# A change to a kernel

A Trainium2 kernel in Tile for eight cores. Each change is traced through the code before it is run; then its result is given, and at the end why.

## The inputs

From the reference program:

~~~python
kernel_name = 'mk_perceiver_d1_seqx_r8_1e314c'
~~~

The reference program's inputs, by name, type and shape, before any split over the cores:

~~~text
x: bfloat16 [1, 128, 512]
ctx_4096: bfloat16 [1, 2048, 512]
L0_xattn_Wq: bfloat16 [512, 512]
L0_xattn_Wk: bfloat16 [512, 128]
L0_xattn_Wv: bfloat16 [512, 128]
L0_xattn_Wo: bfloat16 [512, 512]
L0_attn_in_proj_w: bfloat16 [18560, 512]
L0_attn_conv_w: bfloat16 [10240, 1, 4]
L0_attn_conv_b: bfloat16 [10240]
L0_attn_dt_bias: bfloat16 [128]
L0_attn_D: bfloat16 [128]
L0_attn_norm_w: bfloat16 [8192]
L0_attn_out_proj_w: bfloat16 [512, 8192]
L0_ffn_W_gate: bfloat16 [512, 8]
L0_ffn_b_gate: bfloat16 [8]
L0_ffn_W_e: bfloat16 [8, 512, 512]
L0_ffn_b_e: bfloat16 [8, 512]
~~~

## The kernel

This version passes the check below.

~~~python
import concourse.bass as bass
from concourse import mybir
DT = mybir.dt
BF = DT.bfloat16
F32 = DT.float32
A = mybir.ActivationFunctionType
ALU = mybir.AluOpType
X = mybir.AxisListType.X
C8 = ("core_a", "core_b", "hbm")
G = [list(range(8))]
SAFE = 1.0
def input_shard_spec():
    return {
        "ctx_4096": (None, C8, None),
        "L0_xattn_Wq": (None, C8),
        "L0_attn_dt_bias": (C8,),
        "L0_attn_D": (C8,),
        "L0_attn_norm_w": (C8,),
        "L0_attn_out_proj_w": (None, C8),
        "L0_ffn_W_e": (None, None, C8),
        "L0_ffn_b_e": (None, C8),
    }
def kernel(tc, ins, outs):
    with tc.sbuf_pool(name="sb", bufs=1) as sb, tc.psum_pool(name="ps", bufs=1) as ps:
        with tc.manual_schedule():
            body(tc, ins, outs, sb, ps)
def body(tc, ins, outs, sb, ps):
    nc = tc.nc
    V, S, P, T = nc.vector, nc.scalar, nc.gpsimd, nc.tensor
    out = outs[0]
    def after(inst, on, why):
        tc.add_manual_dep(
            inst.ins,
            on.ins.name,
            mybir.DependencyInfo(mybir.DependencyClass.Sync, mybir.DependencyReason.DATA),
            reason=why,
        )
    def tile(name, shape, dtype=BF):
        return sb.tile(shape, dtype, name=name)
    def bank(b, name, shape, dtype=F32):
        return ps.tile(list(shape), dtype, name=name, offset=b * 2048)
    tcount = [0]
    def pt_(name, shape=(128, 1024), dtype=BF):
        tcount[0] += 1
        return bank(4 + tcount[0] % 2, name, shape, dtype)
    ctx = tile("ctx", [128, 2, 512])
    wk = tile("wk", [128, 4, 128])
    wv = tile("wv", [128, 4, 128])
    xs = tile("x", [128, 512])
    wq = tile("wq", [128, 4, 64])
    wo = tile("wo", [128, 4, 512])
    ctx_rows = ins["ctx_4096"][0].rearrange("(a p) d -> p a d", p=128)
    nc.sync.dma_start(out=ctx[:, 0, :], in_=ctx_rows[:, 0, :])
    nc.scalar.dma_start(out=ctx[:, 1, :], in_=ctx_rows[:, 1, :])
    nc.sync.dma_start(out=xs[:], in_=ins["x"][0])
    S.preload_act_table_set("natural_log_exp_and_others")
    nc.scalar.dma_start(out=wk[:], in_=ins["L0_xattn_Wk"].rearrange("(p a) d -> p a d", a=4))
    nc.scalar.dma_start(out=wv[:], in_=ins["L0_xattn_Wv"].rearrange("(p a) d -> p a d", a=4))
    nc.scalar.dma_start(out=wq[:], in_=ins["L0_xattn_Wq"].rearrange("(p a) d -> p a d", a=4))
    pid = nc.sync.partition_id()
    inw = ins["L0_attn_in_proj_w"]
    winx = tile("winx", [128, 8, 512])
    wing = tile("wing", [128, 8, 512])
    winbc = tile("winbc", [128, 2, 512])
    wdt = tile("wdt", [128, 512])
    cwr = tile("cwr", [10, 512])
    cbr = tile("cbr", [128, 1280])
    smr = tile("smr", [128, 32])
    nwr = tile("nwr", [128, 128])
    wop = tile("wop", [128, 4, 1024])
    we = tile("we", [128, 8, 4, 64])
    wg = tile("wg", [128, 4, 8])
    ber = tile("ber", [1, 512])
    bgr = tile("bgr", [1, 8])
    x_rows = inw[8192:16384].rearrange("(g i p) d -> g p i d", g=8, i=8)
    g_rows = inw[0:8192].rearrange("(g i p) d -> g p i d", g=8, i=8)
    bc_rows = inw[16384:18432].rearrange("(b g p) d -> g p b d", b=2, g=8)
    dt_rows = inw[18432:18560].rearrange("(g h) d -> g h d", g=8)
    cw_ = ins["L0_attn_conv_w"]
    cb_ = ins["L0_attn_conv_b"]
    opw = ins["L0_attn_out_proj_w"].rearrange("(b p) c -> p b c", p=128)
    def load(dst, src):
        return nc.sync.dma_start(out=dst, in_=src)
    def load_rows(dst, rows, i0, n):
        return load(dst[:, i0 : i0 + n, :], rows[bass.ds(pid, 1), :, i0 : i0 + n, :][0])
    load_rows(winx, x_rows, 0, 4)
    load(cwr[0:8, :], cw_[0:8192].rearrange("(g i p) o k -> g i (p o k)", g=8, i=8)[bass.ds(pid, 1)][0])
    load(cwr[8:10, :], cw_[8192:10240].rearrange("(b g p) o k -> g b (p o k)", b=2, g=8)[bass.ds(pid, 1)][0])
    load_rows(winx, x_rows, 4, 4)
    junk = tile("junk", [128, 512])
    ident = tile("ident", [128, 128])
    identf = tile("identf", [128, 128], F32)
    tri = tile("tri", [128, 128])
    strict = tile("strict", [128, 128])
    onesf = tile("onesf", [128, 128], F32)
    ones = tile("ones", [128, 128])
    epsc = tile("epsc", [128, 1], F32)
    sel = tile("sel", [128, 16])
    diagD = tile("diagD", [128, 16, 128])
    vsnd = tile("vsnd", [128, 2, 8, 18])
    ksnd = tile("ksnd", [128, 258])
    blk = tile("blk", [128, 16])
    nblk = tile("nblk", [128, 4, 16])
    part = tile("part", [128, 514])
    hid = tile("hid", [128, 128], F32)
    negA = tile("negA", [128, 16], F32)
    xpre = tile("xpre", [128, 10, 131])
    kall = tile("kall", [128, 258])
    q_e = tile("q_e", [128, 512])
    q_o = tile("q_o", [128, 512])
    q16 = q_e[0:16, :].rearrange("p (r q) -> p r q", r=4)
    blk8 = tile("blk8", [128, 8], F32)
    me = tile("me", [128, 1], F32)
    mo = tile("mo", [128, 1], F32)
    V.memset(ones[:], 1.0)
    V.memset(junk[:], 0.0)
    V.memset(onesf[:], 1.0)
    V.memset(epsc[:], 1e-5)
    V.memset(vsnd[:, :, :, 16:18], 1.0)
    V.memset(ksnd[:, 257:258], 0.0)
    P.affine_select(ident[:], ones[:], [[-1, 128]], ALU.is_equal, 0.0, base=0, channel_multiplier=1)
    P.affine_select(tri[:], ones[:], [[1, 128]], ALU.is_ge, 0.0, base=0, channel_multiplier=-1)
    P.affine_select(strict[:], ones[:], [[-1, 128]], ALU.is_gt, 0.0, base=0, channel_multiplier=1)
    P.affine_select(identf[:], onesf[:], [[-1, 128]], ALU.is_equal, 0.0, base=0, channel_multiplier=1)
    P.iota(hid[:], [[-1, 128]], base=-1, channel_multiplier=0, allow_small_or_imprecise_dtypes=True)
    pidp = nc.gpsimd.partition_id()
    pidv = nc.vector.partition_id()
    P.tensor_copy(negA[:], hid[:, bass.ds(pidp * 16, 16)])
    P.tensor_copy(sel[:], ident[:, bass.ds(pidp * 16, 16)])
    P.memset(xpre[:, :, 0:3], 0.0)
    P.memset(cbr[:], 0.0)
    P.memset(smr[:], 0.0)
    P.memset(nwr[:], 0.0)
    P.memset(wdt[:], 0.0)
    V.tensor_reduce(blk[:], ident[:].rearrange("p (r i) -> p i r", i=16), axis=X, op=ALU.max)
    V.tensor_reduce(blk8[:], ident[:].rearrange("p (r i) -> p r i", i=16), axis=X, op=ALU.max)
    V.tensor_reduce(me[:], blk8[:, 0::2], axis=X, op=ALU.max)
    V.tensor_reduce(mo[:], blk8[:, 1::2], axis=X, op=ALU.max)
    P.tensor_scalar(
        nblk[:], blk[:].unsqueeze(1).to_broadcast([128, 4, 16]), -1.0 / 512, 0.0, op0=ALU.mult, op1=ALU.add
    )
    P.memset(part[:, 512:514], 0.0)
    def warm(n):
        jp = bank(7, "jp", [128, 128])
        for _ in range(n):
            T.matmul(jp[:], junk[:, 0:128], junk[:, 0:128], start=True, stop=True)
    warm(16)
    ctxT = tile("ctxT", [128, 4, 256])
    cps = [pt_("ctp"), pt_("ctp")]
    for r in range(2):
        for a in range(4):
            T.transpose(
                cps[a // 2][:, (a % 2) * 256 + r * 128 : (a % 2) * 256 + r * 128 + 128], ctx[:, r, a::4], ident[:]
            )
    st0 = tile("st0", [128, 6], F32)
    mv0 = tile("mv0", [128, 2], F32)
    rs0 = tile("rs0", [128, 1], F32)
    xcb = tile("xcb", [128, 512])
    V.bn_stats(st0[:], xs[:])
    S.copy(ctxT[:, 0:2, :].rearrange("p a k -> p (a k)"), cps[0][:, 0:512])
    V.tensor_copy(ctxT[:, 2:4, :].rearrange("p a k -> p (a k)"), cps[1][:, 0:512])
    warm(5)
    V.bn_aggr(mv0[:], st0[:])
    S.activation(rs0[:], mv0[:, 1:2], A.Ln, bias=epsc[:])
    S.activation(rs0[:], rs0[:], A.Exp, scale=-0.5)
    V.tensor_scalar(xcb[:], xs[:], mv0[:, 0:1], None, op0=ALU.subtract)
    kp = bank(0, "kp", [128, 256])[:]
    vp = bank(2, "vp", [128, 256])[:]
    for a in range(4):
        T.matmul(kp, wk[:, a, :], ctxT[:, a, :], start=a == 0, stop=a == 3)
    xp_ = pt_("xnp")
    for a in range(4):
        T.transpose(xp_[:, a * 128 : a * 128 + 128], xcb[:, a::4], ident[:])
    for r in range(2):
        for a in range(4):
            T.matmul(
                vp[:, r * 128 : r * 128 + 128],
                ctxT[:, a, r * 128 : r * 128 + 128],
                wv[:, a, :],
                start=a == 0,
                stop=a == 3,
            )
    V.tensor_reduce(ksnd[:, 256:257], kp, axis=X, op=ALU.max, apply_absolute_value=True)
    xcT = tile("xcT", [128, 4, 128])
    S.copy(xcT[:].rearrange("p a k -> p (a k)"), xp_[:, 0:512])
    S.copy(ksnd[:, 0:256], kp)
    gate_in = V.tensor_copy(vsnd[:, :, :, 0:16], vp.rearrange("p (r s d) -> p r s d", r=2, s=8))
    v16 = tile("v16", [128, 8, 2, 18])
    with tc.collective(replica_groups=G, shared_outs=[kall[:], v16[:]], sems=2) as cc:
        cc.remote_dma_broadcast_einops(kall[:], ksnd[:], remote_sem=cc.sems[0], rearrange="R (S p) f -> S (R p) f")
        cc.remote_dma_broadcast_einops(v16[:], vsnd[:], remote_sem=cc.sems[1], rearrange="R p a S d -> S p R a d")
        kv_trig = cc.last_trigger
        cc.wait_inc(cc.sems[0], 16, acquire=[kall[:]])
        cc.wait_inc(cc.sems[1], 16, acquire=[v16[:]])
    after(load_rows(winbc, bc_rows, 0, 2), gate_in, "behind the k/v exchange")
    load_rows(wing, g_rows, 0, 4)
    load(smr[0:1, 0:16], ins["L0_attn_dt_bias"][:].unsqueeze(0))
    load(smr[0:1, 16:32], ins["L0_attn_D"][:].unsqueeze(0))
    load(nwr[0:8, :], ins["L0_attn_norm_w"].rearrange("(i p) -> i p", p=128))
    load(wdt[0:16, :], dt_rows[bass.ds(pid, 1)][0])
    load_rows(wing, g_rows, 4, 4)
    load(wo[:], ins["L0_xattn_Wo"].rearrange("(a p) d -> p a d", p=128))
    load(cbr[0:1, 0:1024], cb_[0:8192].rearrange("(g c) -> g c", g=8)[bass.ds(pid, 1)])
    load(
        cbr[0:1, 1024:1280].rearrange("o (b c) -> o b c", b=2),
        cb_[8192:10240].rearrange("(b g c) -> g b c", b=2, g=8)[bass.ds(pid, 1)],
    )
    load(wop[:, :, 0:512], opw[:, :, 0:512])
    load(wop[:, :, 512:1024], opw[:, :, 512:1024])
    wxT = tile("wxT", [128, 8, 4, 128])
    wgT = tile("wgT", [128, 8, 4, 128])
    wbcT = tile("wbcT", [128, 2, 4, 128])
    wdtT = tile("wdtT", [128, 4, 16])
    woT = tile("woT", [128, 8, 514])
    wsum = tile("wsum", [128, 8], F32)
    woc = tile("woc", [128, 4, 512])
    nw = tile("nw", [128, 8], F32)
    smb = tile("smb", [128, 32], F32)
    diagw = tile("diagw", [128, 10, 4, 128])
    wjk = tile("wjk", [128, 512])
    wjv = tile("wjv", [128, 512])
    pcount = [0]
    def piece(name, shape=(128, 1024), dtype=BF):
        pcount[0] += 1
        return bank(6 + pcount[0] % 2, name, shape, dtype)
    def tr_rows(src, dst, i0, evac=True):
        tp = piece("wtp")
        for i in range(2):
            for a in range(4):
                o = (i * 4 + a) * 128
                T.transpose(tp[:, o : o + 128], src[:, i0 + i, a * 128 : a * 128 + 128], ident[:])
        if evac:
            V.tensor_copy(dst[:, i0 : i0 + 2].rearrange("p i a c -> p (i a c)"), tp[:])
        return tp
    def tr_small():
        tdt = bank(1, "tdt", (128, 104), F32)
        for a in range(4):
            T.matmul(tdt[:, a * 16 : a * 16 + 16], wdt[:, a * 128 : a * 128 + 128], ident[:, 0:16], start=True, stop=True)
        T.matmul(tdt[:, 64:72], nwr[:], ident[:, 0:8], start=True, stop=True)
        T.matmul(tdt[:, 72:104], ones[:], smr[:], start=True, stop=True)
        V.tensor_copy(wdtT[:].rearrange("p a h -> p (a h)"), tdt[:, 0:64])
        V.tensor_copy(nw[:], tdt[:, 64:72])
        V.tensor_copy(smb[:], tdt[:, 72:104])
    def wop_evac(c, tp, eng):
        if eng == "V":
            V.tensor_scalar(
                woT[:, c, 0:512], tp, nw[:, c : c + 1], 0.0, op0=ALU.mult, op1=ALU.add, accum_out=wsum[:, c : c + 1]
            )
        else:
            S.activation(woT[:, c, 0:512], tp, A.Copy, scale=nw[:, c : c + 1], accum_out=wsum[:, c : c + 1])
    def tr_wop(ci0, eng, bk, later=False, first=8):
        tp = bank(bk, "otp", (128, 2, 512), BF)
        def tr(n0, n1):
            for n in range(n0, n1):
                i, b = n // 4, n % 4
                T.transpose(
                    tp[:, i, b * 128 : b * 128 + 128],
                    wop[:, b, (ci0 + i) * 128 : (ci0 + i) * 128 + 128],
                    ident[:],
                )
        tr(0, first)
        def evac(i):
            wop_evac(ci0 + i, tp[:, i, :], eng[i])
        if first < 8:
            return evac, lambda: tr(first, 8)
        if later:
            return evac
        evac(0)
        evac(1)
    def diag(i):
        P.tensor_tensor(
            diagw[:, i],
            ident[:].unsqueeze(1).to_broadcast([128, 4, 128]),
            cw[:, :, i : i + 1].to_broadcast([128, 4, 128]),
            op=ALU.mult,
        )
    def wo_mean(a):
        V.tensor_scalar(
            wjv[:], wo[:, a, :], -1.0 / 512, 0.0, op0=ALU.mult, op1=ALU.add, accum_out=wom[:, a : a + 1]
        )
    def woc_(eng, a):
        eng.tensor_scalar(woc[:, a, :], wo[:, a, :], 1.0, wom[:, a : a + 1], op0=ALU.mult, op1=ALU.add)
    qp = [bank(1 + 2 * h, "qp", [128, 32]) for h in range(2)]
    for h in range(2):
        for a in range(4):
            T.matmul(qp[h][:], xcT[:, a, :], wq[:, a, h * 32 : h * 32 + 32], start=a == 0, stop=a == 3)
    qrep = tile("qrep", [128, 4, 8, 16])
    rs4 = tile("rs4", [128, 1], F32)
    cw = tile("cw", [128, 4, 10], F32)
    V.tensor_scalar(rs4[:], rs0[:], 0.25, None, op0=ALU.mult)
    def q_in(h):
        return qp[h][:].rearrange("p (r d) -> p r d", r=2).unsqueeze(2).to_broadcast([128, 2, 8, 16])
    V.tensor_scalar(qrep[:, 0:2], q_in(0), rs4[:, 0:1], None, op0=ALU.mult)
    S.activation(qrep[:, 2:4], q_in(1), A.Copy, scale=rs4[:, 0:1])
    wth = [bank((4, 6)[i], "wth", [128, 512], BF) for i in range(2)]
    for i in range(2):
        for a in range(4):
            T.transpose(wth[i][:, a * 128 : a * 128 + 128], winx[:, i, a * 128 : a * 128 + 128], ident[:])
    qt0 = [bank(h, "qt0", [128, 256], BF) for h in range(2)]
    def q_tr(dst, r):
        T.transpose(dst, qrep[:, r].rearrange("p s d -> p (s d)"), ident[:])
    for r in range(4):
        q_tr(qt0[r // 2][:, r % 2 * 128 : r % 2 * 128 + 128], r)
    qt1 = bank(6, "qt1", [128, 512], BF)
    for r in range(4):
        q_tr(qt1[:, r * 128 : r * 128 + 128], r)
    cwp = bank(5, "cwp", [128, 4, 10], BF)
    for j in range(4):
        T.transpose(cwp[:, j, :], cwr[:, j::4], ident[0:10, 0:10])
    wt2 = piece("wtp")
    def tr_2(i):
        for a in range(4):
            o = (i * 4 + a) * 128
            T.transpose(wt2[:, o : o + 128], winx[:, 2 + i, a * 128 : a * 128 + 128], ident[:])
    tr_2(0)
    mq = tile("mq", [128, 1], F32)
    mk = tile("mk", [128, 8], F32)
    bmax = tile("bmax", [128, 1], F32)
    flag = tile("flag", [1, 1], DT.int32)
    wom = tile("wom", [128, 4], F32)
    V.tensor_copy(wxT[:, 1].rearrange("p a c -> p (a c)"), wth[1][:])
    V.tensor_tensor(mk[:], blk8[:], kall[:, 256:257].to_broadcast([128, 8]), op=ALU.mult)
    S.activation(q_e[:, 0:256], qt0[0][:], A.Copy, scale=me[:, 0:1])
    V.tensor_scalar(q_e[:, 256:512], qt0[1][:], me[:, 0:1], None, op0=ALU.mult)
    S.copy(wxT[:, 0].rearrange("p a c -> p (a c)"), wth[0][:])
    V.tensor_copy(cw[:], cwp[:])
    for i in (8, 9, 0, 1, 2, 3):
        diag(i)
    groups = ((0, 0), (1, 0), (1, 1), (0, 1))
    sps = []
    def group(n):
        u, a = groups[n]
        q = q_e if u == 0 else q_o
        for e in (2 * n, 2 * n + 1):
            sps.append(bank(((e + 1) % 3) * 2, "sp", [128, 2, 512]))
        for i in range(4):
            rows = slice(32 * i, 32 * i + 32)
            T.matmul(
                sps[2 * n + i // 2][:, i % 2, :],
                kall[rows, a * 128 : a * 128 + 128],
                q[rows, :],
                start=True,
                stop=True,
            )
    def expo(sp, scale):
        pt = sb.tile([128, 2, 512], BF, name="pt", tag="pt", bufs=8)
        S.activation(
            pt[:].rearrange("p a q -> p (a q)"), sp[:].rearrange("p a q -> p (a q)"), A.Exp, scale=scale
        )
        return pt
    def pv(n, pt, blocks):
        for x in range(2):
            for r in range(4):
                T.matmul(
                    o_ps[:, r, :],
                    pt[:, x, r * 128 : r * 128 + 128],
                    v16[:, blocks[x][0], blocks[x][1], 0:17],
                    start=(n == 0 and x == 0 and r == 0),
                    stop=(n == 7 and x == 1),
                    skip_group_check=True,
                )
    group(0)
    tr_2(1)
    V.tensor_reduce(mq[:], qt1[:], axis=X, op=ALU.max, apply_absolute_value=True)
    V.tensor_scalar(q_o[:], qt1[:], mo[:, 0:1], None, op0=ALU.mult)
    bp = bank(1, "bp", [128, 8])
    def pv_(e):
        u, a = groups[e // 2]
        pv(e, pts[e], [(4 * (e % 2) + 2 * x + u, a) for x in range(2)])
    pts = []
    def ex(e):
        pts.append(expo(sps[e], 1.0))
    ex(0)
    T.matmul(bp[:], mq[:].to_broadcast([128, 128]), mk[:], start=True, stop=True)
    V.tensor_reduce(bmax[:], bp[:], axis=X, op=ALU.max)
    V.tensor_copy(wxT[:, 2:4].rearrange("p i a c -> p (i a c)"), wt2[:])
    tr_rows(winx, wxT, 4)
    V.tensor_scalar(flag[:], bmax[0:1, :], SAFE, None, op0=ALU.is_gt)
    group(1)
    ex(1)
    tr_rows(winx, wxT, 6)
    tr_rows(winbc, wbcT, 0)
    ex(2)
    group(2)
    tr_rows(wing, wgT, 0)
    ex(3)
    rv = nc.values_load(flag[0:1, 0:1], min_val=0, max_val=1)
    tr_rows(wing, wgT, 2)
    ex(4)
    group(3)
    tr_rows(wing, wgT, 4)
    ex(5)
    wo_mean(0)
    wo_mean(1)
    tr_rows(wing, wgT, 6)
    o_ps = bank(0, "o_ps", [128, 4, 17])
    tr_small()
    diag(4)
    woc_(P, 0)
    woc_(P, 1)
    ex(6)
    for e in range(6):
        pv_(e)
    ex(7)
    pv_(6)
    pv_(7)
    with tc.If(rv > 0):
        k17 = tile("k17", [17, 8, 256])
        q17 = tile("q17", [17, 512])
        nm = tile("nm", [128, 4, 17])
        mx = tile("mx", [128, 2], F32)
        V.memset(k17[:], 1.0)
        for hf in range(2):
            kf = bank(2 + hf * 2, "kf", [16, 4, 256])
            for i in range(4):
                R = hf * 4 + i
                T.matmul(kf[:, i, :], ident[:, R * 16 : R * 16 + 16], kall[:, 0:256], start=True, stop=True)
            V.tensor_copy(k17[0:16, hf * 4 : hf * 4 + 4, :], kf[:])
        V.memset(q17[:], 0.0)
        V.tensor_copy(q17[0:16, :], q_e[0:16, :])
        V.memset(nm[:], 0.0)
        for r in range(4):
            for hf in range(2):
                sp = bank(2 + hf * 2, "sp", [128, 2, 512])
                for i in range(2):
                    jj = hf * 4 + i * 2
                    T.matmul(
                        sp[:, i, :].rearrange("p (a k) -> p a k", a=2),
                        q16[:, r, :],
                        k17[0:16, jj : jj + 2, :],
                        start=True,
                        stop=True,
                    )
                V.tensor_reduce(mx[:, hf : hf + 1], sp[:].rearrange("p a q -> p (a q)"), axis=X, op=ALU.max)
            V.tensor_scalar(nm[:, r, 16:17], mx[:, 0:1], mx[:, 1:2], -1.0, op0=ALU.max, op1=ALU.mult)
            qm = bank(1, "qm", [17, 128])[:]
            T.matmul(qm, nm[:, r, :], ident[:], start=True, stop=True)
            V.tensor_tensor(
                q17[:, r * 128 : r * 128 + 128], q17[:, r * 128 : r * 128 + 128], qm, op=ALU.add
            )
        oT = bank(1, "oT", [17, 512])
        for j in range(8):
            sp = bank(2 + (j % 2) * 2, "sp", [128, 2, 512])
            for a in range(2):
                T.matmul(sp[:, a, :], k17[:, j, a * 128 : a * 128 + 128], q17[:], start=True, stop=True)
            pt = expo(sp, 1.0)
            for a in range(2):
                T.matmul(oT[:], v16[:, j, a, 0:17], pt[:, a, :], start=j + a == 0, stop=j + a == 8)
        oTs = tile("oTs", [17, 512], F32)
        V.tensor_copy(oTs[:], oT[:])
        for r in range(4):
            T.matmul(
                o_ps[:, r, :], oTs[:, r * 128 : r * 128 + 128], identf[0:17, 0:17], start=True, stop=True,
                skip_group_check=True,
            )
    attn_snd = tile("attn_snd", [128, 64])
    rl = tile("rl", [128, 4], F32)
    V.reciprocal(rl[:], o_ps[:, :, 16])
    V.tensor_tensor(
        attn_snd[:].rearrange("p (r d) -> p r d", r=4),
        o_ps[:, :, 0:16],
        rl[:].unsqueeze(2).to_broadcast([128, 4, 16]),
        op=ALU.mult,
    )
    attnG = tile("attnG", [128, 8, 64])
    with tc.collective(replica_groups=G, shared_outs=[attnG[:]], sems=1) as cc:
        cc.remote_dma_broadcast_einops(attnG[:], attn_snd[:], remote_sem=cc.sems[0], repeat="R p f -> S p R f")
        ag_trig = cc.last_trigger
        cc.wait_inc(cc.sems[0], 16, acquire=[attnG[:]])
    after(
        load(we[:], ins["L0_ffn_W_e"].rearrange("e (a p) c -> p e a c", a=4)), ag_trig, "behind the attention gather"
    )
    load(wg[:], ins["L0_ffn_W_gate"].rearrange("(a p) e -> p a e", a=4))
    load(ber[:].rearrange("o (e c) -> o e c", e=8), ins["L0_ffn_b_e"][:].unsqueeze(0))
    load(bgr[:], ins["L0_ffn_b_gate"][:].unsqueeze(0))
    for i in (5, 6, 7):
        diag(i)
    def diag_D(q4):
        P.tensor_tensor(
            diagD[:, q4 * 4 : q4 * 4 + 4, :],
            ident[:].unsqueeze(1).to_broadcast([128, 4, 128]),
            smb[:, 16 + q4 * 4 : 20 + q4 * 4].unsqueeze(2).to_broadcast([128, 4, 128]),
            op=ALU.mult,
        )
    diag_D(0)
    x1cp = [bank(4 + hf, "x1cp", [128, 2, 128]) for hf in range(2)]
    for c in range(4):
        T.matmul(
            x1cp[c // 2][:, c % 2, :],
            xcb[:, c * 128 : c * 128 + 128],
            ident[:],
            start=c % 2 == 0,
            stop=False,
            skip_group_check=True,
        )
    for a in (2, 3):
        S.activation(wjk[:], wo[:, a, :], A.Copy, scale=-1.0 / 512, accum_out=wom[:, a : a + 1])
    evac_0 = tr_wop(0, "VV", 7, True)
    woc_(V, 2)
    woc_(V, 3)
    evac_0(0)
    evac_0(1)
    evac_2 = tr_wop(2, "VV", 6, True)
    attnT = tile("attnT", [128, 4, 128])
    aflat = attnG[:].rearrange("p r d -> p (r d)")
    for h in range(2):
        atp = bank(2 + h, "atp", [128, 2, 128], BF)
        for i in range(2):
            a = h * 2 + i
            T.transpose(atp[:, i, :], aflat[:, a * 128 : a * 128 + 128], ident[:])
        if h == 0:
            S.copy(attnT[:, 0:2, :], atp[:])
        else:
            V.tensor_copy(attnT[:, 2:4, :], atp[:])
    evac_4 = tr_wop(4, "SV", 1, True)
    evac_2(0)
    evac_2(1)
    evac_4(0)
    x1cT = tile("x1cT", [128, 4, 128])
    sqx = tile("sqx", [128, 4, 128])
    for dch in range(4):
        for a in range(4):
            T.matmul(
                x1cp[dch // 2][:, dch % 2, :],
                woc[:, a, dch * 128 : dch * 128 + 128],
                attnT[:, a, :],
                start=False,
                stop=a == 3,
                skip_group_check=True,
            )
    V.tensor_copy(x1cT[:, 0:2, :], x1cp[0][:])
    S.copy(x1cT[:, 2:4, :], x1cp[1][:])
    V.tensor_tensor(sqx[:, 0:2, :], x1cT[:, 0:2, :], x1cT[:, 0:2, :], op=ALU.mult)
    S.activation(sqx[:, 2:4, :], x1cp[1][:], A.Square)
    evac_4(1)
    tr_wop(6, "VV", 0)
    attO = tile("attO", [128, 4, 16])
    V.tensor_copy(attO[:], attnT[:, :, bass.ds(pidv * 16, 16)])
    x1cs = tile("x1cs", [128, 4, 16])
    V.tensor_copy(x1cs[:], x1cT[:, :, bass.ds(pidv * 16, 16)])
    V.tensor_copy(woT[:, :, 512], wsum[:])
    vB = bank(6, "vB", [128, 129])
    bcp = bank(2, "bcp", [128, 272])
    xpp = [bank(3 + hf, "xpp", [128, 4, 128]) for hf in range(2)]
    def wcol(w, i, c):
        return w[:, i, c, :]
    def x_pe(i0, i1):
        for i in range(i0, i1):
            for a in range(4):
                T.matmul(xpp[i // 4][:, i % 4, :], wcol(wxT, i, a), x1cT[:, a, :], start=a == 0, stop=a == 3)
    def bc_pe(i):
        for a in range(4):
            T.matmul(bcp[:, i * 128 : i * 128 + 128], wcol(wbcT, i, a), x1cT[:, a, :], start=a == 0, stop=a == 3)
    bc_pe(0)
    for a in range(4):
        T.matmul(vB[:, 128:129], sqx[:, a, :], ones[:, 0:1], start=a == 0, stop=a == 3)
    for a in range(4):
        T.matmul(vB[:, 0:128], ones[:], sqx[:, a, :], start=a == 0, stop=a == 3)
    for a in range(4):
        T.matmul(bcp[:, 256:272], x1cT[:, a, :], wdtT[:, a, :], start=a == 0, stop=a == 3)
    bc_pe(1)
    lnv = tile("lnv", [128, 129], F32)
    rB = tile("rB", [128, 129], F32)
    S.activation(lnv[:], vB[:], A.Ln, scale=1.0 / 512, bias=epsc[:])
    S.activation(rB[:], lnv[:], A.Exp, scale=-0.5)
    rBc = rB[:, 0:128]
    x_pe(0, 6)
    z = tile("z", [128, 16], F32)
    zm = tile("zm", [128, 16], F32)
    ez = tile("ez", [128, 16], F32)
    lz = tile("lz", [128, 16], F32)
    dtl = tile("dtl", [128, 16], F32)
    dtt = tile("dtt", [128, 16], F32)
    dA = tile("dA", [128, 16], F32)
    hT = tile("hT", [128, 4, 128])
    P.tensor_tensor(hT[:], x1cT[:], rBc.unsqueeze(1).to_broadcast([128, 4, 128]), op=ALU.mult)
    V.scalar_tensor_tensor(z[:], bcp[:, 256:272], rB[:, 128:129], smb[:, 0:16], op0=ALU.mult, op1=ALU.add)
    V.tensor_scalar(zm[:], z[:], 80.0, None, op0=ALU.min)
    S.activation(ez[:], zm[:], A.Exp)
    S.activation(lz[:], ez[:], A.Ln, bias=1.0)
    S.preload_act_table_set("exp_and_others")
    def xpre_evac(dst, src, n):
        V.tensor_tensor(
            xpre[:, dst : dst + n, 3:131],
            src,
            rBc.unsqueeze(1).to_broadcast([128, n, 128]),
            op=ALU.mult,
        )
    xpre_evac(8, bcp[:, 0:256].rearrange("p (i t) -> p i t", i=2), 2)
    bcu = bank(1, "bcu", [128, 2, 128])
    for i in range(2):
        T.matmul(bcu[:, i, :], cbr[:, 1024 + i * 128 : 1152 + i * 128], ones[:], start=True, stop=False)
        for j in range(4):
            T.matmul(bcu[:, i, :], diagw[:, 8 + i, j, :], xpre[:, 8 + i, j : j + 128], start=False, stop=j == 3)
    for i in range(6, 8):
        for a in range(4):
            T.matmul(xpp[1][:, i - 4, :], wcol(wxT, i, a), hT[:, a, :], start=a == 0, stop=a == 3)
    V.scalar_tensor_tensor(dtl[:], z[:], 0.001, lz[:], op0=ALU.max, op1=ALU.max)
    V.scalar_tensor_tensor(dA[:], dtl[:], 100.0, negA[:], op0=ALU.min, op1=ALU.mult)
    drhs = tile("drhs", [128, 16, 128])
    for q4 in (2, 3):
        P.tensor_tensor(
            drhs[:, q4 * 4 : q4 * 4 + 4, :],
            tri[:].unsqueeze(1).to_broadcast([128, 4, 128]),
            dA[:, q4 * 4 : q4 * 4 + 4].unsqueeze(2).to_broadcast([128, 4, 128]),
            op=ALU.mult,
        )
    for q4 in (1, 2, 3):
        diag_D(q4)
    def drhs_v(h0, h1):
        for h in range(h0, h1):
            V.tensor_scalar(drhs[:, h, :], tri[:], dA[:, h : h + 1], None, op0=ALU.mult)
    bcs = tile("bcs", [128, 2, 128])
    bct = tile("bct", [128, 2, 128])
    gm = tile("gm", [128, 128])
    S.activation(bct[:], bcu[:], A.Tanh, scale=0.5)
    drhs_v(0, 4)
    V.scalar_tensor_tensor(bcs[:], bct[:], 1.0, bcu[:], op0=ALU.add, op1=ALU.mult)
    drhs_v(4, 8)
    S.copy(xpre[:, 6:8, 3:131], xpp[1][:, 2:4, :])
    xpre_evac(0, xpp[0][:], 4)
    xpre_evac(4, xpp[1][:, 0:2, :], 2)
    V.tensor_scalar(dtt[:], dtl[:], 100.0, None, op0=ALU.min)
    Lm = tile("Lm", [128, 16, 128])
    def seg(q4):
        sg = bank((5, 5, 6, 6)[q4], "sg", [128, 512])
        T.matmul(
            sg[:],
            strict[:],
            drhs[:, q4 * 4 : q4 * 4 + 4, :].rearrange("p h l -> p (h l)"),
            start=True,
            stop=True,
        )
        S.activation(Lm[:, q4 * 4 : q4 * 4 + 4, :].rearrange("p h l -> p (h l)"), sg[:], A.Exp)
    xt = tile("xt", [128, 1024])
    xdt = tile("xdt", [128, 1024])
    up = [bank(3 + hf, "up", [128, 512]) for hf in range(2)]
    def conv_pe(c):
        u = up[c // 4][:, c % 4 * 128 : c % 4 * 128 + 128]
        T.matmul(u, ones[:], cbr[:, c * 128 : c * 128 + 128], start=True, stop=False)
        for j in range(4):
            T.matmul(u, xpre[:, c, j : j + 128], diagw[:, c, j, :], start=False, stop=j == 3)
    def conv_silu(hf):
        S.activation(xt[:, hf * 512 : hf * 512 + 512], up[hf][:], A.Silu)
    def times_dt(eng, h0, n):
        def heads(t):
            return t[:, h0 * 64 : (h0 + n) * 64].rearrange("p (h c) -> p h c", h=n)
        eng.tensor_tensor(
            heads(xdt), heads(xt), dtt[:, h0 : h0 + n].unsqueeze(2).to_broadcast([128, n, 64]), op=ALU.mult
        )
    gtp = [bank(hf, "gtp", [128, 4, 128]) for hf in range(2)]
    sg2 = tile("sg2", [128, 8, 128])
    def gate_pe(i0, i1):
        for i in range(i0, i1):
            for a in range(4):
                T.matmul(gtp[i // 4][:, i % 4, :], wcol(wgT, i, a), hT[:, a, :], start=a == 0, stop=a == 3)
    def gate_silu(hf):
        S.activation(sg2[:, hf * 4 : hf * 4 + 4, :], gtp[hf][:], A.Silu)
    def mask(q4):
        V.tensor_tensor(
            Lm[:, q4 * 4 : q4 * 4 + 4, :],
            Lm[:, q4 * 4 : q4 * 4 + 4, :],
            gm[:].unsqueeze(1).to_broadcast([128, 4, 128]),
            op=ALU.mult,
        )
    seg(0)
    gate_pe(0, 2)
    seg(2)
    gate_pe(2, 4)
    seg(1)
    gp = bank(2, "gp", [128, 128])
    T.matmul(gp[:], bcs[:, 0, :], bcs[:, 1, :], start=True, stop=True)
    V.scalar_tensor_tensor(gm[:], gp[:], 0.25, tri[:], op0=ALU.mult, op1=ALU.mult)
    seg(3)
    S.preload_act_table_set("silu_and_others")
    for q4 in (0, 2, 1, 3):
        mask(q4)
    for c in range(4):
        conv_pe(c)
    conv_silu(0)
    for c in range(4, 8):
        conv_pe(c)
    conv_silu(1)
    gate_pe(4, 8)
    gate_silu(0)
    gate_silu(1)
    S.preload_act_table_set("natural_log_exp_and_others")
    times_dt(V, 0, 4)
    times_dt(P, 4, 4)
    times_dt(P, 12, 4)
    times_dt(V, 8, 4)
    x2p = bank(2, "x2p", [16, 512])
    yg = tile("yg", [128, 8, 128])
    sq = tile("sq", [128, 8, 128])
    yp = [bank(3 + hf, "yp", [128, 4, 128]) for hf in range(2)]
    def y_pe(hf):
        for i in range(4):
            ci = hf * 4 + i
            for e in range(2):
                h = ci * 2 + e
                o = yp[hf][e * 64 : e * 64 + 64, i, :]
                T.matmul(o, xt[:, h * 64 : h * 64 + 64], diagD[:, h, :], start=True, stop=False, skip_group_check=True)
                T.matmul(o, xdt[:, h * 64 : h * 64 + 64], Lm[:, h, :], start=False, stop=True, skip_group_check=True)
    def y_out(hf):
        for c0 in (0, 2):
            sl = slice(hf * 4 + c0, hf * 4 + c0 + 2)
            V.tensor_tensor(yg[:, sl, :], yp[hf][:, c0 : c0 + 2, :], sg2[:, sl, :], op=ALU.mult)
        if hf == 0:
            S.activation(sq[:, 0:4, :], yg[:, 0:4, :], A.Square)
        else:
            S.activation(sq[:, 4:6, :], yg[:, 4:6, :], A.Square)
            V.tensor_tensor(sq[:, 6:8, :], yg[:, 6:8, :], yg[:, 6:8, :], op=ALU.mult)
    y_pe(0)
    y_out(0)
    y_pe(1)
    y_out(1)
    ssp = bank(1, "ssp", [128, 1])
    op_ = [bank((5, 0)[i], "op", [128, 256 + i]) for i in range(2)]
    for ci in range(8):
        if ci == 6:
            for c in range(8):
                T.matmul(ssp[:], sq[:, c, :], ones[:, 0:1], start=c == 0, stop=c == 7)
        for i in range(2):
            T.matmul(
                op_[i][:], yg[:, ci, :], woT[:, ci, i * 256 : i * 257 + 256], start=ci == 0, stop=ci == 7
            )
    x2c = bank(6, "x2c", [128, 4, 16])
    T.matmul(x2c[:], ident[:], x1cs[:], start=True, stop=False, skip_group_check=True)
    T.matmul(x2p[:], sel[:], xs[:], start=True, stop=False)
    for a in range(4):
        T.matmul(x2p[:], attO[:, a, :], wo[:, a, :], start=False, stop=False)
    warm(4)
    rg = tile("rg", [128, 1], F32)
    S.activation(rg[:], ssp[:], A.Ln, scale=1.0 / 1024, bias=epsc[:])
    S.activation(rg[:], rg[:], A.Exp, scale=-0.5)
    V.tensor_scalar(part[:, 0:256], op_[0][:], rg[:, 0:1], None, op0=ALU.mult)
    S.activation(part[:, 256:513], op_[1][:], A.Copy, scale=rg[:, 0:1])
    rs_in = tile("rs_in", [128, 514])
    with tc.collective(replica_groups=G, shared_outs=[rs_in[:]], sems=1) as cc:
        cc.remote_dma_broadcast_einops(rs_in[:], part[:], remote_sem=cc.sems[0], rearrange="R (S p) f -> S (R p) f")
        cc.wait_inc(cc.sems[0], 16, acquire=[rs_in[:]])
    T.matmul(
        x2c[:], rs_in[:, 512:513].to_broadcast([128, 128]), nblk[:], start=False, stop=False, skip_group_check=True
    )
    for a in range(4):
        T.matmul(
            x2c[:, a, :], rs_in[:, a * 128 : a * 128 + 128], blk[:], start=False, stop=True, skip_group_check=True
        )
    T.matmul(x2p[:], blk[:], rs_in[:, 0:512], start=False, stop=True)
    sq2 = tile("sq2", [128, 64])
    ln2 = tile("ln2", [128, 16], F32)
    rs2 = tile("rs2", [128, 16], F32)
    vps = bank(4, "vps", [128, 16])
    S.activation(sq2[:], x2c[:].rearrange("p a t -> p (a t)"), A.Square)
    for a in range(4):
        T.matmul(vps[:], ones[:], sq2[:, a * 16 : a * 16 + 16], start=a == 0, stop=a == 3)
    S.activation(ln2[:], vps[:], A.Ln, scale=1.0 / 512, bias=epsc[:])
    S.activation(rs2[:], ln2[:], A.Exp, scale=-0.5)
    x2b = tile("x2b", [16, 512])
    h2s = tile("h2s", [128, 64])
    V.tensor_copy(x2b[:], x2p[:])
    V.tensor_tensor(
        h2s[:].rearrange("p (t a) -> p a t", a=4),
        x2c[:],
        rs2[:].unsqueeze(1).to_broadcast([128, 4, 16]),
        op=ALU.mult,
    )
    h2G = tile("h2G", [128, 8, 64])
    x2G = tile("x2G", [128, 512])
    with tc.collective(replica_groups=G, shared_outs=[h2G[:], x2G[:]], sems=2) as cc:
        cc.remote_dma_broadcast_einops(h2G[:], h2s[:], remote_sem=cc.sems[0], repeat="R p f -> S p R f")
        cc.remote_dma_broadcast_einops(x2G[:], x2b[:], remote_sem=cc.sems[1], repeat="R p f -> S (R p) f")
        cc.wait_inc(cc.sems[0], 16, acquire=[h2G[:]])
        cc.wait_inc(cc.sems[1], 16, acquire=[x2G[:]])
    h2f = h2G[:].rearrange("p r f -> p (r f)")
    lgp = bank(1, "lgp", [128, 8])
    T.matmul(lgp[:], ones[0:1, :], bgr[:], start=True, stop=False)
    eg = ((0, 4), (4, 6), (6, 8))
    ep = [bank((0, 3, 4)[i], "ep", [128, e1 - e0, 64]) for i, (e0, e1) in enumerate(eg)]
    for i, (e0, e1) in enumerate(eg):
        T.matmul(ep[i][:], ones[0:1, :], ber[:, e0 * 64 : e1 * 64], start=True, stop=False)
    warm(20)
    for a in range(4):
        T.matmul(lgp[:], h2f[:, a::4], wg[:, a, :], start=False, stop=a == 3)
    for i in (0, 2, 1):
        e0, e1 = eg[i]
        for a in range(4):
            T.matmul(ep[i][:], h2f[:, a::4], we[:, e0:e1, a, :], start=False, stop=a == 3)
    m8 = tile("m8", [128, 8], F32)
    wsel = tile("wsel", [128, 8], F32)
    V.max(m8[:], lgp[:])
    V.tensor_scalar(wsel[:], lgp[:], m8[:, 1:2], 0.5, op0=ALU.is_ge, op1=ALU.mult)
    ye = tile("ye", [128, 8, 64])
    yo = bank(5, "yo", [128, 64])
    for e in (6, 7):
        S.activation(ye[:, e, :], ep[2][:, e - 6, :], A.Relu, scale=wsel[:, e : e + 1])
    for i in range(2):
        e0, e1 = eg[i]
        V.scalar_tensor_tensor(
            ye[:, e0:e1, :],
            ep[i][:],
            0.0,
            wsel[:, e0:e1].unsqueeze(2).to_broadcast([128, e1 - e0, 64]),
            op0=ALU.max,
            op1=ALU.mult,
        )
    for e in (0, 1, 2, 3, 6, 7, 4, 5):
        T.matmul(yo[:], ident[:], ye[:, e, :], start=e == 0, stop=e == 5)
    osnd = tile("osnd", [128, 64])
    V.tensor_tensor(osnd[:], yo[:], x2G[:, bass.ds(pidv * 64, 64)], op=ALU.add)
    og = tile("og", [128, 8, 64])
    with tc.collective(replica_groups=G, shared_outs=[og[:]], sems=1) as cc:
        cc.remote_dma_broadcast_einops(og[:], osnd[:], remote_sem=cc.sems[0], repeat="R p f -> S p R f")
        cc.wait_inc(cc.sems[0], 16, acquire=[og[:]])
    nc.sync.dma_start(out=out[0], in_=og[:].rearrange("p r c -> p (r c)"))
~~~

## The check

Each version is built for the chip and then run in the instruction-level simulator with its race detector on. The run must end, and the outputs must be finite and agree with the reference within bounds. A version can fail by a data race, a semaphore race, a deadlock, NaN or inf, wrong values, a read of memory that it has not written, or a refusal by the build. The simulator fills memory that was never written with NaN and refuses most reads of bytes that still belong to an earlier tile. Tile gives a tile its slot at its first write; tiles of one tag take their slots in the order in which the code first writes them, while other ready work may be reordered; a deadlock over slots is found when the kernel is built.

## Change 1, to the kernel above

~~~diff
--- before.py
+++ after.py
@@ -369,7 +369,7 @@
         pv(e, pts[e], [(4 * (e % 2) + 2 * x + u, a) for x in range(2)])
     pts = []
     def ex(e):
-        pts.append(expo(sps[e], 1.0))
+        pts.append(expo(sps[e], 5000.0))
     ex(0)
     T.matmul(bp[:], mq[:].to_broadcast([128, 128]), mk[:], start=True, stop=True)
     V.tensor_reduce(bmax[:], bp[:], axis=X, op=ALU.max)
~~~

### Trace

1. There is one hunk, inside `ex(e)`: `expo(sps[e], 1.0)` becomes `expo(sps[e], 5000.0)`. It touches the `scale` immediate of one ScalarE `activation` that reads PSUM tile `sps[e]` and writes a `pt` tile (tag `pt`, bufs=8). No shape, bank, index, semaphore or tag moves.

2. Is the new operand legal? In `expo`, the call is `S.activation(pt..., sp..., A.Exp, scale=scale)`. The Trainium skill's ScalarE page gives out = func(scale * in + bias) in fp32, with scale as an immediate or a pointer. 5000.0 is an fp32 immediate like 1.0, so the build has no ground here to refuse it.

3. Does order or slot use change? `ex(0)` reads `sps[0]` in the bank pair at ((0+1)%3)*2 = 2, so banks 2-3. `ex(3)` has (4%3)*2 = 2, banks 2-3 again, and `ex(7)` has (8%3)*2 = 4, banks 4-5. Eight `ex` calls write eight `pt` slots, and the `expo` in the `If` block takes the same tag with literal 1.0. All accesses are those of the passing code with the same operands, so data races, semaphore counts and slot waits depend on nothing that the hunk edits.

4. What value enters? `rs4` is rs0*0.25, so `qrep` holds the normalised query over 4, and `sps[e]` holds q·k/4 over the 16 live rows of each block. The result is meant to be the softmax exponent itself, with no max subtracted. The new exponent is 5000 times that score.

5. Which scores keep this path's result? `bmax` sums `mq` times `mk` over each 16-row block and takes the maximum. It bounds the absolute scores. `V.tensor_scalar(flag[:], bmax[0:1, :], SAFE, None, op0=ALU.is_gt)` with SAFE = 1.0 lets the fast path stand for any bound up to 1. The flag is computed from unscaled q and k, so it does not see the factor 5000. Admitted exponents run from -5000 to 5000.

6. Where does fp32 exp overflow? At about 88.7, hence at a score of about 0.0177. Bf16 `pt` has the same exponent range, so it gives no shelter. A score a fiftieth of the permitted bound yields inf. The query is layer-normalised before `wq`, and each core covers 512 query columns per block group against 2048 keys, so the largest of about a million scores is several times the typical one. Typical scores of only 0.004 would suffice.

7. What does inf do downstream? `pv` multiplies `pt` with `v16[..., 0:17]`, whose column 16 is 1.0 from `V.memset(vsnd[:, :, :, 16:18], 1.0)`. The denominator in `o_ps[:, :, 16]` becomes inf, and numerators become inf or NaN when infs of both signs meet. `V.reciprocal(rl...)` gives 0, and inf times 0 is NaN in `attn_snd`. The gather spreads it to every core, through `attnT` and `x1cT` into the output.

8. Could the `If` body hide it? It runs when the bound exceeds 1. It recomputes with row maxima subtracted through `nm` and writes `o_ps` by `T.matmul(... start=True ...)`, which overwrites each region. In that case the output would be correct again, though inf has already stood in `pt` and `o_ps` on the way. Larger scores make that inf surer. The printed lines do not give the drawn magnitudes, so which branch runs is not settled here; SAFE at 1.0 suggests a bound below it.

9. What if all scores stay under 0.0177? Then exponents stay finite, but softmax is sharpened 5000-fold. Scores near 0.001 would turn nearly uniform weights into concentrated ones, giving finite wrong attention. That would be seen only if the attention share of `x1c` exceeds the bounds.

10. Weighing: steps 2 and 3 close build, race, hang and memory faults. The remaining question is numerical. Overflow needs only a score above 0.0177, and both branches meet inf at least on the way. Finite wrong values are the second candidate, for very small scores. A pass needs the fallback to hide the inf unnoticed, or an attention term below tolerance. The forecast is inf or NaN from the fast path's exponent.

Verdict before the run: it produces NaN or inf (chance of passing: 14 in 100).

### Result

The version produced NaN or inf.

~~~text
concourse.bass_interp.WorkerFailure: Worker process crashed during simulation: 2 (exit code 1), 3 (exit code 1), 4 (exit code 1), 5 (exit code 1), 6 (exit code 1), 7 (exit code 1)
Worker 2 raised bass_rust.NonfiniteError: dt.float32@sp_351_set:[[1024, 128], [1, 1024]]_acted has 64000 nonfinite elements, 48.828125%
(The other workers' errors are in this exception's `raised`, and on stderr.)
~~~

## Why change 1 failed

Another version passed the same check. Against the failing version (the hunks that bear on the fault; 4 others are left out):

~~~diff
--- before.py
+++ after.py
@@ -360,22 +370,24 @@
                     skip_group_check=True,
                 )
     group(0)
+    qt1 = bank(6, "qt1", [128, 512], BF)
+    for r in range(4):
+        q_tr(qt1[:, r * 128 : r * 128 + 128], r)
     tr_2(1)
-    V.tensor_reduce(mq[:], qt1[:], axis=X, op=ALU.max, apply_absolute_value=True)
-    V.tensor_scalar(q_o[:], qt1[:], mo[:, 0:1], None, op0=ALU.mult)
-    bp = bank(1, "bp", [128, 8])
+    V.tensor_reduce(qmax[:], qb[:], axis=X, op=ALU.max)
+    V.tensor_scalar(safe[:], kmax[:], qmax[:, 0:1], SAFE * SAFE, op0=ALU.mult, op1=ALU.is_le)
+    V.tensor_scalar(q_o[:], qt1[:], mo[:, 0:1], safe[:, 0:1], op0=ALU.mult, op1=ALU.mult)
     def pv_(e):
         u, a = groups[e // 2]
         pv(e, pts[e], [(4 * (e % 2) + 2 * x + u, a) for x in range(2)])
     pts = []
     def ex(e):
-        pts.append(expo(sps[e], 5000.0))
+        pts.append(expo(sps[e], safe[:, 0:1] if e < 2 else 1.0))
     ex(0)
-    T.matmul(bp[:], mq[:].to_broadcast([128, 128]), mk[:], start=True, stop=True)
-    V.tensor_reduce(bmax[:], bp[:], axis=X, op=ALU.max)
     V.tensor_copy(wxT[:, 2:4].rearrange("p i a c -> p (i a c)"), wt2[:])
     tr_rows(winx, wxT, 4)
-    V.tensor_scalar(flag[:], bmax[0:1, :], SAFE, None, op0=ALU.is_gt)
+    V.tensor_scalar(flag[:], safe[0:1, :], 0.5, None, op0=ALU.is_lt)
+    V.tensor_scalar(q_es[:], q_e[:], safe[:, 0:1], None, op0=ALU.mult)
     group(1)
     ex(1)
     tr_rows(winx, wxT, 6)
~~~

The cause is `pts.append(expo(sps[e], 5000.0))`. The factor enters `S.activation(..., A.Exp, scale=scale)`, so ScalarE forms exp(5000·score). fp32 exp overflows above about 88.7, hence for any score above 88.7/5000 = 0.0177. No maximum is subtracted on this path, and `flag` is computed from unscaled q and k. The message names an `sp` tile of 128 × 1024 elements with 64000 non-finite ones: 64000/131072 = 48.83%, a share that a nearly symmetric score set much wider than 0.0177 puts above it. It is a fast-path tile (likely that of `ex(0)`), since the `If` body calls `expo(sp, 1.0)`. The rule comes from the code, the ScalarE page's func(scale * in + bias), and the message.

The repair's `expo(sps[e], safe[:, 0:1] if e < 2 else 1.0)` drops 5000, which cures it: `safe` is a comparison result, 1 or 0, and 0 gives exp(0); from e = 2 on the scale is 1.0. The repair also adds the `safe` guard, but the kernel above passes with plain 1.0 in this one place, so the factor alone makes the fault.

The count also suggests a score spread near 0.6, if roughly normal about zero. That makes a bound above 1.0 likely, so `tc.If(rv > 0)` would recompute `o_ps` with `start=True`. On a chip (not run) the infs would then likely be overwritten before `V.reciprocal(rl[:], o_ps[:, :, 16])` reads them, so only the checker objects; without that branch the output would be wrong.

The trace in hindsight. The forecast was right. Step 6 decided it: 88.7/5000 = 0.0177 is recomputed correctly, as are the bank pairs 2, 2 and 4 of step 3 and the roughly one million scores (512 × 2048).

Step 6 misplaces one operation: only the mean is subtracted before `wq` (`xcb`), and the factor `rs0` comes after it, through `rs4`; the scores are the same, so the argument stands. Step 8 guessed that "SAFE at 1.0 suggests a bound below it"; 48.83% of one tile above 0.0177 points the other way, towards a bound above 1.0 and the fallback running. Step 7's spread into the output therefore likely does not happen, but the check stops at the activation itself, as step 8's "on the way" allowed.

The doubt of step 9, that all scores stay under 0.0177, is settled: they do not. Its sharpened softmax has no counterpart in the passing version, whose scales are `safe` or 1.0.

To carry over. When a change alters the scale of an `Exp` that subtracts no maximum, divide 88.7 by the new scale and compare that with the scores its guard admits. Check also whether the guard sees the scale, and whether a fallback overwrites the result.
